# A change to a kernel

A Trainium2 kernel in raw Bass. Each change is traced through the code before it is run; then its result is given, and at the end why.

## The inputs

From the reference program:

~~~python
kernel_name = 'mk_gnn_ffn_d1_gnn_r32_be9f9b'
~~~

The reference program's inputs, by name, type and shape:

~~~text
x: float32 [96, 1024]
src: int32 [3072]
dst: int32 [3072]
edge_type_5: int32 [3072]
L0_gnn_edge_type_weights: float32 [4]
L0_gnn_wq: float32 [1024, 1024]
L0_gnn_bq: float32 [1024]
L0_gnn_wk: float32 [1024, 1024]
L0_gnn_bk: float32 [1024]
L0_gnn_wv: float32 [1024, 1024]
L0_gnn_bv: float32 [1024]
L0_gnn_wiq: float32 [1024, 1024]
L0_gnn_biq: float32 [1024]
L0_gnn_wik: float32 [1024, 1024]
L0_gnn_bik: float32 [1024]
L0_gnn_wiv: float32 [1024, 1024]
L0_gnn_biv: float32 [1024]
L0_gnn_wo: float32 [1024, 1024]
L0_gnn_bo: float32 [1024]
L0_ffn_ternary_weight: int32 [1024, 1024]
L0_ffn_bias: float32 [1024]
L0_ffn_act_scale: float32 []
~~~

## The kernel

This version passes the check below.

~~~python
from contextlib import ExitStack
import concourse.bass as bass
from concourse import mybir
ALU = mybir.AluOpType
ACT = mybir.ActivationFunctionType
AX = mybir.AxisListType
F32 = mybir.dt.float32
BF16 = mybir.dt.bfloat16
I32 = mybir.dt.int32
U32 = mybir.dt.uint32
P = 128
N = 96
F = 1024
T = F // P
W = 512
H = 16
D = F // H
HG = 4
E = 3072
EG = 64
EC = E // P
VC = 6
LAYERS = 7
PROJ = LAYERS * T
WO = 6 * T
SLOTS = 24
WAIT_FOR_X = 13
LN_EPS = 1e-5
SCALE = 1.0 / 8.0
QB = 127.0
ROUND = 1.5 * 2.0 ** 23
BIG = 3.0e38
NO_EDGE = -3.0e38
ORDER = (0, 2, 1, 3)
BIAS = 0
BO = 6 * T
FFN_BIAS = 7 * T
ETW = 8 * T
ACTS = ETW + 4
SMALL = ACTS + 1
IDENT = 0
IOTA = IDENT + P
RANK = IOTA + N
DIAG = RANK + 1
CONST = DIAG + N
VOTES_AFTER = (6, 11, 16, 21)
SCORES_AFTER = (32, 33)
ATT_TURN_AFTER = (37, 39, 41, 43)
V_TURN_FROM = 41
EXP_FROM = 33
ATT_COPY_AFTER = (38, 40, 42, 44)
FETCH_AFTER = (7, 12, 17, 22)
EARLY = 4
def gnn_ffn(nc, x_in, x_turned, small, const, edges, w_proj, w_ternary, out):
    ctx = ExitStack()
    with ctx:
        def sb(name, shape, dt=F32):
            return ctx.enter_context(nc.sbuf_tensor(name, shape, dt))
        def sem(name):
            return ctx.enter_context(nc.semaphore(name))
        slots = sb("slots", [P, SLOTS, F])
        w_bf = sb("w_bf", [P, T, F], BF16)
        small_sb = sb("small_sb", [P, SMALL])
        const_sb = sb("const_sb", [P, CONST])
        x = sb("x", [N, F])
        xn = sb("xn", [N, F])
        xn_t = sb("xn_t", [P, T, N])
        x_t = sb("x_t", [P, T, N])
        act_t = sb("act_t", [P, T, N])
        qk2 = sb("qk2", [P, 2 * T, N])
        v2_t = sb("v2_t", [P, T, N])
        v2 = sb("v2", [N, F])
        att = sb("att", [N, H, N])
        att_t = sb("att_t", [N, H, N])
        out_t = sb("out_t", [P, T, N])
        scratch = sb("scratch", [P, W], BF16)
        ln = sb("ln", [N, 16])
        warm = sb("warm", [P, 4])
        neg_max = sb("neg_max", [N, H])
        ssm = sb("ssm", [N, H])
        rsm = sb("rsm", [N, H])
        y = sb("y", [P, T, N])
        sq = sb("sq", [P, T, N])
        all_mean = sb("all_mean", [P, P])
        half_mean = sb("half_mean", [P, P])
        pivot = sb("pivot", [P, N])
        part = sb("part", [P, 3, N])
        less = sb("less", [P, 3, N])
        stat = sb("stat", [P, 8, N])
        base = sb("base", [P, T, N])
        z = sb("z", [P, T, N])
        xi_t = sb("xi_t", [P, T, N], BF16)
        scl = sb("scl", [P, 6])
        res = sb("res", [P, T, N])
        edges_sb = sb("edges_sb", [P, 3 * EC], I32)
        edges_f = sb("edges_f", [P, 3 * EC])
        typ3 = sb("typ3", [P, EC])
        lvl = sb("lvl", [P, EC])
        vote_w = sb("vote_w", [P, EC])
        src_is = sb("src_is", [P, VC, N], BF16)
        src_hot = sb("src_hot", [P, VC, N], BF16)
        dst_hot = sb("dst_hot", [P, VC, N], BF16)
        new_votes = att[:].rearrange("p (g b a) n -> p g b a n", g=4, b=2)
        winner = sb("winner", [N, 2, 2, N])
        code = sb("code", [N, N], U32)
        sixth = sb("sixth", [N, N])
        typ = sb("typ", [N, N])
        is_typ = sb("is_typ", [N, 4, N], U32)
        mask = sb("mask", [N, N])
        wsp = sb("wsp", [N, 8, 4])
        proj_ps = ctx.enter_context(nc.psum_tensor("proj_ps", [P, 2, W], F32))
        turn_ps = ctx.enter_context(nc.psum_tensor("turn_ps", [P, 2, W], F32))
        mid = ctx.enter_context(nc.psum_tensor("mid", [P, 4, W], F32))
        s_x = [sem("s_x0"), sem("s_x1")]
        s_small = sem("s_small")
        s_const = sem("s_const")
        s_edges = sem("s_edges")
        s_x_t = sem("s_x_t")
        landed = [sem(f"landed{j}") for j in range(SLOTS)]
        pool_step = sem("pool_step")
        dve_step = sem("dve_step")
        s_var = sem("s_var")
        s_std = sem("s_std")
        s_xn = sem("s_xn")
        s_xn_turned = sem("s_xn_turned")
        xn_t_first = sem("xn_t_first")
        xn_t_second = sem("xn_t_second")
        chunk_done = sem("chunk_done")
        evacuated = sem("evacuated")
        hot_is = sem("hot_is")
        hot_ready = sem("hot_ready")
        votes_done = sem("votes_done")
        votes_read = sem("votes_read")
        votes_kept = sem("votes_kept")
        s_etw = sem("s_etw")
        s_exp_w = sem("s_exp_w")
        s_scores = sem("s_scores")
        s_max = sem("s_max")
        s_exp = sem("s_exp")
        s_inv = sem("s_inv")
        s_att = sem("s_att")
        s_att_turned = sem("s_att_turned")
        s_att_t = sem("s_att_t")
        v2_turned = sem("v2_turned")
        v2_ready = sem("v2_ready")
        values_done = sem("values_done")
        out_t_ready = sem("out_t_ready")
        base_x = sem("base_x")
        y_ready = sem("y_ready")
        half_sum = sem("half_sum")
        s_pivot_ps = sem("s_pivot_ps")
        s_pivot = sem("s_pivot")
        less_ready = sem("less_ready")
        y_less = sem("y_less")
        squares = sem("squares")
        parts = sem("parts")
        s_mean_ps = sem("s_mean_ps")
        s_msq_ps = sem("s_msq_ps")
        s_mean = sem("s_mean")
        s_limit = sem("s_limit")
        base_out = sem("base_out")
        s_xi = sem("s_xi")
        wbf_pool = sem("wbf_pool")
        wbf_act = sem("wbf_act")
        s_ffn = sem("s_ffn")
        s_fin = sem("s_fin")
        s_out = sem("s_out")
        ident = const_sb[:, IDENT:IDENT + P]
        iota = const_sb[:, IOTA:IOTA + N]
        def four(ap):
            return ap.rearrange("p (t n) -> p t n", t=4)
        def column(j):
            return small_sb[:, j:j + 1]
        block = ctx.enter_context(nc.Block())
        @block.sync
        def _(sp):
            for h in range(2):
                sp.dma_start(x[:, h * W:(h + 1) * W], x_in[:, h * W:(h + 1) * W]).then_inc(s_x[h], 16)
            sp.dma_start(const_sb[:], const).then_inc(s_const, 16)
            for g in range(PROJ + T):
                if g == 2:
                    sp.dma_start(edges_sb[:], edges).then_inc(s_edges, 16)
                if g == WO:
                    sp.dma_start(x_t[:], x_turned).then_inc(s_x_t, 16)
                if g >= SLOTS:
                    sp.wait_ge(chunk_done, g - SLOTS + 1)
                if g < PROJ:
                    sp.dma_start(slots[:, g % SLOTS, :], w_proj[g // T, g % T]).then_inc(landed[g % SLOTS], 16)
                else:
                    sp.dma_start(slots[:, g % SLOTS, :].bitcast(I32),
                                 w_ternary[g - PROJ]).then_inc(landed[g % SLOTS], 16)
            sp.wait_ge(s_fin, 1)
            sp.dma_start(out[:, 0:EARLY, :], res[:, 0:EARLY, :]).then_inc(s_out, 16)
            sp.wait_ge(s_fin, 1 + T - EARLY)
            sp.dma_start(out[:, EARLY:T, :], res[:, EARLY:T, :]).then_inc(s_out, 16)
            sp.wait_ge(s_out, 32)
        @block.gpsimd
        def _(pool):
            steps = [0]
            def step(ins):
                steps[0] += 1
                ins.then_inc(pool_step, 1)
                pool.wait_ge(pool_step, steps[0])
            nc.gpsimd.memset(scratch[:], 0.0)
            nc.gpsimd.memset(winner[:], 0.0)
            nc.gpsimd.memset(mask[:], NO_EDGE)
            nc.gpsimd.memset(half_mean[:], 2.0 / F)
            step(nc.gpsimd.memset(all_mean[:], 1.0 / F))
            pool.wait_ge(s_edges, 16)
            step(nc.gpsimd.tensor_copy(edges_f[:], edges_sb[:]))
            etype = edges_f[:, 2 * EC:3 * EC]
            nc.gpsimd.tensor_scalar(typ3[:], etype, 4.0, 0.5, ALU.is_equal, ALU.mult)
            nc.gpsimd.tensor_scalar(lvl[:], etype, 0.0, 2.5, ALU.is_equal, ALU.mult)
            step(nc.gpsimd.tensor_scalar(vote_w[:], etype, 0.5, 0.5, ALU.mult, ALU.add))
            step(nc.gpsimd.tensor_tensor(lvl[:], lvl[:], typ3[:], ALU.add))
            step(nc.gpsimd.tensor_tensor(lvl[:], lvl[:], vote_w[:], ALU.add))
            pool.wait_ge(s_const, 16)
            step(nc.gpsimd.tensor_scalar(vote_w[:], lvl[:], const_sb[:, RANK:RANK + 1], 1.0, ALU.mult, ALU.mult))
            for i in range(4):
                pool.wait_ge(hot_is, i + 1)
                nc.gpsimd.tensor_tensor(src_hot[:], src_is[:],
                                        vote_w[:, i * VC:(i + 1) * VC].unsqueeze(2).to_broadcast([P, VC, N]),
                                        ALU.mult).then_inc(hot_ready, 1)
            for n in range(4):
                heads = slice(ORDER[n] * HG, (ORDER[n] + 1) * HG)
                pool.wait_ge(s_inv, n + 1)
                nc.gpsimd.tensor_tensor(att[:, heads, :], att[:, heads, :],
                                        rsm[:, heads].unsqueeze(2).to_broadcast([N, HG, N]),
                                        ALU.mult).then_inc(s_att, 1)
            pool.wait_ge(s_x_t, 16)
            pool.wait_ge(s_small, 16)
            nc.gpsimd.tensor_tensor(x_t[:], x_t[:], small_sb[:, BO:BO + T].unsqueeze(2).to_broadcast([P, T, N]),
                                    ALU.add).then_inc(base_x, 1)
            pool.wait_ge(s_pivot, 1)
            pool.wait_ge(base_x, 1)
            nc.gpsimd.tensor_tensor(less[:], x_t[:, 5:T, :], pivot[:].unsqueeze(1).to_broadcast([P, 3, N]),
                                    ALU.subtract).then_inc(less_ready, 1)
            step(nc.gpsimd.tensor_tensor(base[:], pivot[:].unsqueeze(1).to_broadcast([P, T, N]),
                                         small_sb[:, FFN_BIAS:FFN_BIAS + T].unsqueeze(2).to_broadcast([P, T, N]),
                                         ALU.add))
            for j in range(0, T, 2):
                g = PROJ + j
                pool.wait_ge(landed[g % SLOTS], 16 * (g // SLOTS + 1))
                nc.gpsimd.tensor_scalar(w_bf[:, j, :], slots[:, g % SLOTS, :].bitcast(I32), -1.0, 1.0, ALU.add,
                                        ALU.mult).then_inc(wbf_pool, 1)
            pool.wait_ge(y_less, 4)
            nc.gpsimd.tensor_tensor(base[:], base[:], y[:], ALU.add).then_inc(base_out, 1)
        @block.scalar
        def _(act):
            act.dma_start(small_sb[:], small).then_inc(s_small, 16)
            def evacuate(g, dst):
                act.wait_ge(chunk_done, g + 1)
                nc.scalar.activation(dst, proj_ps[:, g % 2, 0:N], ACT.Identity,
                                     bias=column(BIAS + g)).then_inc(evacuated, 1)
            def fetch_votes(i):
                act.wait_ge(votes_done, i + 1)
                act.wait_ge(votes_kept, 3 * i + 3)
                for g in (0, 2):
                    cols = 4 * N if g == 0 else 2 * N
                    nc.scalar.activation(new_votes[:, g:g + 2, :, :, :].rearrange("p g b a n -> p g (b a n)")[:, :, 0:cols],
                                         mid[0:N, g:g + 2, 0:cols], ACT.Copy).then_inc(votes_read, 1)
            def exponentials(n, first):
                act.wait_ge(s_max, n + 1)
                g = ORDER[n]
                for a in range(g * HG + first, g * HG + first + 2):
                    last = nc.scalar.activation(att[:, a, :], att[:, a, :], ACT.Exp, bias=neg_max[:, a:a + 1],
                                                accum_out=ssm[:, a:a + 1])
                if first == 2:
                    last.then_inc(s_exp, 1)
            def att_copy(n):
                g = ORDER[n]
                act.wait_ge(s_att_turned, n + 1)
                nc.scalar.activation(att_t[:, g * HG:(g + 1) * HG, :], four(mid[0:N, g, 0:4 * N]),
                                     ACT.Copy).then_inc(s_att_t, 1)
            act.wait_ge(dve_step, 1)
            nc.scalar.activation(warm[:, 1:2], warm[:, 0:1], ACT.Sqrt)
            act.wait_ge(s_var, 1)
            nc.scalar.activation(ln[:, 14:15], ln[:, 13:14], ACT.Sqrt, bias=warm[0:N, 0:1]).then_inc(s_std, 1)
            act.wait_ge(s_xn_turned, 1)
            nc.scalar.activation(xn_t[:, 0:4, :], four(turn_ps[:, 0, 0:4 * N]), ACT.Copy).then_inc(xn_t_first, 1)
            act.wait_ge(s_etw, 1)
            nc.scalar.activation(wsp[:, 1, :], wsp[:, 0, :], ACT.Exp, scale=-1.0).then_inc(s_exp_w, 1)
            act.wait_ge(s_small, 16)
            for g in range(WO):
                layer, o = g // T, g % T
                if layer % 2 == 0:
                    evacuate(g, act_t[:, o, :])
                elif layer < 5:
                    evacuate(g, qk2[:, layer // 2 * T + o, :])
                else:
                    evacuate(g, v2_t[:, o, :])
                if g in FETCH_AFTER:
                    fetch_votes(FETCH_AFTER.index(g))
                if EXP_FROM <= g < EXP_FROM + 8:
                    n, first = (g - EXP_FROM) // 2, (g - EXP_FROM) % 2 * 2
                    exponentials(n, first)
                if g in ATT_COPY_AFTER:
                    att_copy(ATT_COPY_AFTER.index(g))
            nc.scalar.activation(warm[:, 3:4], warm[:, 0:1], ACT.Sqrt)
            def convert(j):
                g = PROJ + j
                act.wait_ge(landed[g % SLOTS], 16 * (g // SLOTS + 1))
                nc.scalar.activation(w_bf[:, j, :], slots[:, g % SLOTS, :].bitcast(I32), ACT.Copy,
                                     bias=-1.0).then_inc(wbf_act, 1)
            act.wait_ge(s_pivot_ps, 1)
            nc.scalar.activation(pivot[:], turn_ps[:, 0, 0:N], ACT.Copy).then_inc(s_pivot, 1)
            act.wait_ge(y_less, 1)
            nc.scalar.activation(sq[:, 0:5, :], y[:, 0:5, :], ACT.Square).then_inc(squares, 1)
            for i in range(2):
                act.wait_ge(y_less, 2 + i)
                nc.scalar.activation(sq[:, 5 + i, :], y[:, 5 + i, :], ACT.Square).then_inc(squares, 1)
            convert(1)
            act.wait_ge(y_less, 4)
            nc.scalar.activation(sq[:, 7, :], y[:, 7, :], ACT.Square).then_inc(squares, 1)
            act.wait_ge(s_var, 2)
            nc.scalar.activation(stat[:, 4, :], stat[:, 3, :], ACT.Sqrt).then_inc(s_std, 1)
            for j in (3, 5, 7):
                convert(j)
        @block.tensor
        def _(pe):
            def keep_clock(n):
                for _ in range(n):
                    nc.tensor.matmul(mid[0:N, 3, :], scratch[:, 0:N], scratch[:], start=True, stop=True)
            pe.wait_ge(pool_step, 1)
            keep_clock(WAIT_FOR_X)
            pe.wait_ge(s_const, 16)
            for u in range(T):
                if u % 4 == 0:
                    pe.wait_ge(s_xn, u // 4 + 1)
                mm = nc.tensor.transpose(turn_ps[:, u // 4, (u % 4) * N:(u % 4 + 1) * N], xn[:, u * P:(u + 1) * P],
                                         ident[0:N, 0:N])
                if u % 4 == 3:
                    mm.then_inc(s_xn_turned, 1)
            def weights_landed(g):
                pe.wait_ge(landed[g % SLOTS], 16 * (g // SLOTS + 1))
            def product(g, k, operand):
                for c in range(0, P, D):
                    mm = nc.tensor.matmul(proj_ps[c:c + D, g % 2, 0:N], slots[:, g % SLOTS, k * P + c:k * P + c + D],
                                          operand[:, k, :], start=(k == 0), stop=(k == T - 1))
                return mm
            def project(g):
                layer, o = g // T, g % T
                weights_landed(g)
                if g >= 2:
                    pe.wait_ge(evacuated, g - 1)
                for k in range(T):
                    if g == 0 and k == 0:
                        pe.wait_ge(xn_t_first, 1)
                    if g == 0 and k == 4:
                        pe.wait_ge(xn_t_second, 1)
                    if layer % 2 == 1 and o == 0 and k == T - 1:
                        pe.wait_ge(evacuated, g)
                    mm = product(g, k, xn_t if layer % 2 == 0 else act_t)
                mm.then_inc(chunk_done, 1)
            def votes(i):
                pe.wait_ge(hot_ready, i + 1)
                if i >= 1:
                    pe.wait_ge(votes_read, 2 * i)
                for c in range(VC):
                    pair = c % 2
                    for g in range(2):
                        part_ = slice(EG * g, EG * g + EG)
                        bk = 2 * (c // 2 // 2) + g
                        col = (2 * (c // 2 % 2) + pair) * N
                        mm = nc.tensor.matmul(mid[0:N, bk, col:col + N], src_hot[part_, c, :], dst_hot[part_, c, :],
                                              start=True, stop=True)
                mm.then_inc(votes_done, 1)
            def scores(first):
                for i in range(HG):
                    for g in ORDER[first:first + 2]:
                        par, u = g // 2, (g % 2) * HG + i
                        rows = slice(D * par, D * par + D)
                        mm = nc.tensor.matmul(mid[0:N, g, i * N:(i + 1) * N], qk2[rows, u, :], qk2[rows, T + u, :],
                                              start=True, stop=True)
                        if i == HG - 1:
                            mm.then_inc(s_scores, 1)
            def att_turn(n):
                g = ORDER[n]
                pe.wait_ge(s_att, n + 1)
                for i in range(HG):
                    mm = nc.tensor.transpose(mid[0:N, g, i * N:(i + 1) * N], att[:, g * HG + i, :], ident[0:N, 0:N])
                mm.then_inc(s_att_turned, 1)
            def v_turn(u):
                pe.wait_ge(evacuated, 5 * T + u + 1)
                if u >= 2:
                    pe.wait_ge(v2_ready, u - 1)
                nc.tensor.transpose(turn_ps[0:N, u % 2, 0:P], v2_t[:, u, :], ident).then_inc(v2_turned, 1)
            def weighted_values(u):
                pe.wait_ge(v2_ready, u + 1)
                pe.wait_ge(s_att_t, 2 * (u // HG) + 2)
                if u >= 2:
                    pe.wait_ge(out_t_ready, u - 1)
                for par in range(2):
                    h = 2 * u + par
                    a = (2 * par + u // HG) * HG + u % HG
                    mm = nc.tensor.matmul(mid[D * par:D * par + D, 2 * (u % 2), 0:N], v2[:, h * D:(h + 1) * D],
                                          att_t[:, a, :], start=True, stop=True)
                mm.then_inc(values_done, 1)
            for g in range(WO):
                project(g)
                if g in VOTES_AFTER:
                    votes(VOTES_AFTER.index(g))
                if g == SCORES_AFTER[0]:
                    pe.wait_ge(evacuated, 4 * T)
                    pe.wait_ge(votes_read, 8)
                if g in SCORES_AFTER:
                    first = 2 * SCORES_AFTER.index(g)
                    scores(first)
                if g in ATT_TURN_AFTER:
                    att_turn(ATT_TURN_AFTER.index(g))
                if g >= V_TURN_FROM:
                    v_turn(g - V_TURN_FROM)
                if g >= V_TURN_FROM + 1:
                    weighted_values(g - V_TURN_FROM - 1)
            weights_landed(WO)
            pe.wait_ge(evacuated, WO - 1)
            pe.wait_ge(out_t_ready, 5)
            for k in range(5):
                product(WO, k, out_t)
            v_turn(7)
            weighted_values(6)
            weights_landed(WO + 1)
            pe.wait_ge(evacuated, WO)
            for k in range(5):
                product(WO + 1, k, out_t)
            weighted_values(7)
            pe.wait_ge(out_t_ready, 7)
            for g in (WO, WO + 1):
                for k in (5, 6):
                    product(g, k, out_t)
            pe.wait_ge(out_t_ready, 8)
            for g in (WO, WO + 1):
                product(g, 7, out_t).then_inc(chunk_done, 1)
            for g in range(WO + 2, PROJ):
                weights_landed(g)
                if g < PROJ - 1:
                    pe.wait_ge(y_ready, g - WO - 1)
                else:
                    pe.wait_ge(y_less, 2)
                for k in range(T):
                    mm = product(g, k, out_t)
                mm.then_inc(chunk_done, 1)
                if g == WO + 4:
                    pe.wait_ge(half_sum, 1)
                    nc.tensor.matmul(turn_ps[:, 0, 0:N], half_mean[:], part[:, 0, :], start=True,
                                     stop=True).then_inc(s_pivot_ps, 1)
            pe.wait_ge(parts, 2)
            nc.tensor.matmul(turn_ps[:, 1, 0:N], all_mean[:], part[:, 1, :], start=True, stop=False)
            nc.tensor.matmul(mid[:, 1, 0:N], all_mean[:], part[:, 2, :], start=True, stop=False)
            pe.wait_ge(y_less, 4)
            nc.tensor.matmul(turn_ps[:, 1, 0:N], all_mean[:], y[:, 7, :], start=False, stop=True).then_inc(s_mean_ps, 1)
            pe.wait_ge(squares, 4)
            nc.tensor.matmul(mid[:, 1, 0:N], all_mean[:], sq[:, 7, :], start=False, stop=True).then_inc(s_msq_ps, 1)
            for k in range(T):
                pe.wait_ge(s_xi, k // 4 + 1)
                for o in range(EARLY):
                    if k == 0:
                        if o % 2 == 0:
                            pe.wait_ge(wbf_pool, o // 2 + 1)
                        else:
                            pe.wait_ge(wbf_act, o // 2 + 1)
                    mm = nc.tensor.matmul(mid[:, 0, o * N:(o + 1) * N], w_bf[:, o, k * P:(k + 1) * P], xi_t[:, k, :],
                                          start=(k == 0 and o == 0), stop=(k == T - 1), skip_group_check=True)
            mm.then_inc(s_ffn, 1)
            for o in range(EARLY, T):
                if o % 2 == 0:
                    pe.wait_ge(wbf_pool, o // 2 + 1)
                else:
                    pe.wait_ge(wbf_act, o // 2 + 1)
                ps = proj_ps[:, o % 2, 0:N] if o < EARLY + 2 else mid[:, 2 + o % 2, 0:N]
                for k in range(T):
                    mm = nc.tensor.matmul(ps, w_bf[:, o, k * P:(k + 1) * P], xi_t[:, k, :], start=(k == 0),
                                          stop=(k == T - 1))
                mm.then_inc(s_ffn, 1)
        @block.vector
        def _(dve):
            steps = [0]
            def step(ins):
                steps[0] += 1
                ins.then_inc(dve_step, 1)
                dve.wait_ge(dve_step, steps[0])
            step(nc.vector.memset(warm[:], LN_EPS))
            dve.wait_ge(s_x[0], 16)
            nc.vector.bn_stats(ln[:, 0:6], x[:, 0:W])
            dve.wait_ge(s_x[1], 16)
            step(nc.vector.bn_stats(ln[:, 6:12], x[:, W:F]))
            nc.vector.bn_aggr(ln[:, 12:14], ln[:, 0:12]).then_inc(s_var, 1)
            dve.wait_ge(s_small, 16)
            step(nc.vector.tensor_scalar(wsp[:, 3, :], small_sb[0:N, ETW:ETW + 4], 0.0, None, ALU.max))
            nc.vector.scalar_tensor_tensor(out=wsp[:, 0, :], in0=wsp[:, 3, :], scalar=2.0,
                                           in1=small_sb[0:N, ETW:ETW + 4], op0=ALU.mult,
                                           op1=ALU.subtract).then_inc(s_etw, 1)
            dve.wait_ge(s_std, 1)
            step(nc.vector.reciprocal(ln[:, 15:16], ln[:, 14:15]))
            for h in range(2):
                cols = slice(h * W, (h + 1) * W)
                nc.vector.tensor_scalar(xn[:, cols], x[:, cols], ln[:, 12:13], ln[:, 15:16], ALU.subtract,
                                        ALU.mult).then_inc(s_xn, 1)
            dve.wait_ge(s_xn_turned, 2)
            nc.vector.tensor_copy(xn_t[:, 4:8, :], four(turn_ps[:, 1, 0:4 * N])).then_inc(xn_t_second, 1)
            dve.wait_ge(s_const, 16)
            dve.wait_ge(pool_step, 1)
            step(nc.vector.tensor_copy(winner[:, 0, 0, :], const_sb[0:N, DIAG:DIAG + N]))
            dve.sem_inc(votes_kept, 3)
            dve.wait_ge(pool_step, 6)
            def one_hots(i):
                if i >= 1:
                    dve.wait_ge(votes_done, i)
                nc.vector.tensor_tensor(dst_hot[:], iota.unsqueeze(1).to_broadcast([P, VC, N]),
                                        edges_f[:, EC + i * VC:EC + (i + 1) * VC].unsqueeze(2).to_broadcast([P, VC, N]),
                                        ALU.is_equal)
                nc.vector.tensor_tensor(src_is[:], iota.unsqueeze(1).to_broadcast([P, VC, N]),
                                        edges_f[:, i * VC:(i + 1) * VC].unsqueeze(2).to_broadcast([P, VC, N]),
                                        ALU.is_equal).then_inc(hot_is, 1)
            def keep_votes(i):
                dve.wait_ge(votes_read, 2 * i + 2)
                for b in range(VC // 2):
                    dve.wait_ge(votes_kept, 3 * i + b + 3)
                    dve.nop(nofuse=True)
                    new = new_votes[:, 2 * (b // 2):2 * (b // 2) + 2, b % 2, :, :]
                    nc.vector.copy_predicated(winner[:], new.bitcast(U32), new).then_inc(votes_kept, 1)
            one_hots(0)
            e, zt, zz, poly = wsp[:, 1, :], wsp[:, 5, :], wsp[:, 6, :], wsp[:, 7, :]
            dve.wait_ge(s_exp_w, 1)
            step(nc.vector.tensor_scalar(wsp[:, 2, :], e, 2.0, None, ALU.add))
            step(nc.vector.reciprocal(wsp[:, 2, :], wsp[:, 2, :]))
            step(nc.vector.tensor_tensor(zt, e, wsp[:, 2, :], ALU.mult))
            step(nc.vector.tensor_tensor(zz, zt, zt, ALU.mult))
            step(nc.vector.tensor_scalar(poly, zz, 1.0 / 15.0, None, ALU.mult))
            for n in (13.0, 11.0, 9.0, 7.0, 5.0, 3.0):
                step(nc.vector.scalar_tensor_tensor(out=poly, in0=poly, scalar=1.0 / n, in1=zz, op0=ALU.add, op1=ALU.mult))
            step(nc.vector.scalar_tensor_tensor(out=poly, in0=poly, scalar=1.0, in1=zt, op0=ALU.add, op1=ALU.mult))
            step(nc.vector.scalar_tensor_tensor(out=wsp[:, 4, :], in0=poly, scalar=2.0, in1=wsp[:, 3, :],
                                                op0=ALU.mult, op1=ALU.add))
            for i in range(1, 4):
                one_hots(i)
                keep_votes(i - 1)
            act_scale = small_sb[:, ACTS:ACTS + 1]
            step(nc.vector.tensor_scalar(scl[:, 0:1], act_scale, 1e-5, None, ALU.max))
            step(nc.vector.reciprocal(scl[:, 1:2], scl[:, 0:1]))
            step(nc.vector.tensor_tensor(scl[:, 2:3], act_scale, act_scale, ALU.is_equal))
            step(nc.vector.tensor_scalar(scl[:, 3:4], scl[:, 0:1], BIG, None, ALU.is_lt))
            step(nc.vector.tensor_scalar(scl[:, 4:5], scl[:, 0:1], BIG, None, ALU.min))
            step(nc.vector.tensor_tensor(scl[:, 4:5], scl[:, 4:5], scl[:, 3:4], ALU.mult))
            step(nc.vector.tensor_tensor(scl[:, 4:5], scl[:, 4:5], scl[:, 2:3], ALU.mult))
            keep_votes(3)
            def build_mask():
                dve.wait_ge(votes_kept, 15)
                final = winner[:, 0, 0, :]
                dve.nop(nofuse=True)
                for q in range(1, 4):
                    kept = winner[:, q % 2, q // 2, :]
                    step(nc.vector.copy_predicated(final, kept.bitcast(U32), kept))
                step(nc.vector.tensor_scalar(code[:], final.bitcast(U32), 22, None, ALU.logical_shift_right))
                step(nc.vector.tensor_scalar(sixth[:], code[:], 63.5, 1.0 / 6.0, ALU.subtract, ALU.mult))
                step(nc.vector.tensor_scalar(sixth[:], sixth[:], ROUND, ROUND, ALU.add, ALU.subtract))
                step(nc.vector.scalar_tensor_tensor(out=typ[:], in0=sixth[:], scalar=-6.0, in1=code[:],
                                                    op0=ALU.mult, op1=ALU.add))
                for t in range(4):
                    last = nc.vector.tensor_scalar(is_typ[:, t, :], typ[:], 62.0 + t, None, ALU.is_equal)
                step(last)
                for t in range(4):
                    step(nc.vector.copy_predicated(mask[:], is_typ[:, t, :], wsp[:, 4, t:t + 1].to_broadcast([N, N])))
            build_mask()
            for n in range(4):
                g = ORDER[n]
                heads = slice(g * HG, (g + 1) * HG)
                dve.wait_ge(s_scores, n + 1)
                step(nc.vector.scalar_tensor_tensor(
                    out=att[:, heads, :], in0=four(mid[0:N, g, 0:4 * N]), scalar=SCALE,
                    in1=mask[:].unsqueeze(1).to_broadcast([N, HG, N]), op0=ALU.mult, op1=ALU.add))
                nc.vector.tensor_reduce(neg_max[:, heads], att[:, heads, :], AX.X, ALU.max,
                                        negate=True).then_inc(s_max, 1)
            for n in range(4):
                heads = slice(ORDER[n] * HG, (ORDER[n] + 1) * HG)
                dve.wait_ge(s_exp, n + 1)
                nc.vector.reciprocal(rsm[:, heads], ssm[:, heads]).then_inc(s_inv, 1)
            def values_copy(u):
                dve.wait_ge(v2_turned, u + 1)
                nc.vector.tensor_copy(v2[:, u * P:(u + 1) * P], turn_ps[0:N, u % 2, 0:P]).then_inc(v2_ready, 1)
            def out_copy(u):
                dve.wait_ge(values_done, u + 1)
                nc.vector.tensor_copy(out_t[:, u, :], mid[:, 2 * (u % 2), 0:N]).then_inc(out_t_ready, 1)
            values_copy(0)
            for u in range(1, T):
                values_copy(u)
                out_copy(u - 1)
            out_copy(T - 1)
            dve.wait_ge(base_x, 1)
            for o in range(5):
                dve.wait_ge(chunk_done, WO + o + 1)
                nc.vector.tensor_tensor(y[:, o, :], proj_ps[:, o % 2, 0:N], x_t[:, o, :], ALU.add).then_inc(y_ready, 1)
                if o == 3:
                    dve.wait_ge(y_ready, 4)
                    nc.vector.tensor_reduce(part[:, 0, :], y[:, 0:4, :].rearrange("p t n -> p n t"), AX.X,
                                            ALU.add).then_inc(half_sum, 1)
            dve.wait_ge(s_pivot, 1)
            dve.wait_ge(y_ready, 5)
            nc.vector.tensor_tensor(y[:, 0:5, :], y[:, 0:5, :], pivot[:].unsqueeze(1).to_broadcast([P, 5, N]),
                                    ALU.subtract).then_inc(y_less, 1)
            dve.wait_ge(less_ready, 1)
            for o in (5, 6):
                dve.wait_ge(chunk_done, WO + o + 1)
                nc.vector.tensor_tensor(y[:, o, :], proj_ps[:, o % 2, 0:N], less[:, o - 5, :],
                                        ALU.add).then_inc(y_less, 1)
            dve.wait_ge(y_less, 3)
            nc.vector.tensor_reduce(part[:, 1, :], y[:, 0:7, :].rearrange("p t n -> p n t"), AX.X,
                                    ALU.add).then_inc(parts, 1)
            dve.wait_ge(squares, 3)
            nc.vector.tensor_reduce(part[:, 2, :], sq[:, 0:7, :].rearrange("p t n -> p n t"), AX.X,
                                    ALU.add).then_inc(parts, 1)
            dve.wait_ge(chunk_done, PROJ)
            nc.vector.tensor_tensor(y[:, 7, :], proj_ps[:, 1, 0:N], less[:, 2, :], ALU.add).then_inc(y_less, 1)
            mean, mean_sq, var, bound = stat[:, 0, :], stat[:, 1, :], stat[:, 2, :], stat[:, 6, :]
            dve.wait_ge(s_mean_ps, 1)
            step(nc.vector.tensor_copy(mean, turn_ps[:, 1, 0:N]))
            step(nc.vector.tensor_tensor(mean_sq, mean, mean, ALU.mult))
            dve.wait_ge(s_msq_ps, 1)
            step(nc.vector.scalar_tensor_tensor(out=var, in0=mean_sq, scalar=-1.0, in1=mid[:, 1, 0:N], op0=ALU.mult,
                                                op1=ALU.add))
            nc.vector.tensor_scalar(stat[:, 3, :], var, 0.0, LN_EPS, ALU.max, ALU.add).then_inc(s_var, 1)
            step(nc.vector.tensor_tensor(stat[:, 5, :], var, var, ALU.is_equal))
            step(nc.vector.tensor_scalar(bound, stat[:, 5, :], QB, ROUND, ALU.mult, ALU.add))
            dve.wait_ge(s_std, 2)
            step(nc.vector.reciprocal(stat[:, 7, :], stat[:, 4, :]))
            def over_tiles(ap):
                return ap.unsqueeze(1).to_broadcast([P, 4, N])
            for h in range(2):
                tiles = slice(4 * h, 4 * h + 4)
                step(nc.vector.tensor_tensor(z[:, tiles, :], y[:, tiles, :], over_tiles(mean), ALU.subtract))
                step(nc.vector.scalar_tensor_tensor(out=z[:, tiles, :], in0=z[:, tiles, :], scalar=scl[:, 1:2],
                                                    in1=over_tiles(stat[:, 7, :]), op0=ALU.mult, op1=ALU.mult))
                step(nc.vector.scalar_tensor_tensor(out=z[:, tiles, :], in0=z[:, tiles, :], scalar=ROUND,
                                                    in1=over_tiles(bound), op0=ALU.add, op1=ALU.min))
                nc.vector.tensor_scalar(xi_t[:, tiles, :], z[:, tiles, :], ROUND - QB, ROUND, ALU.max,
                                        ALU.subtract).then_inc(s_xi, 1)
            dve.wait_ge(base_out, 1)
            dve.wait_ge(s_ffn, 1)
            nc.vector.scalar_tensor_tensor(out=res[:, 0:EARLY, :], in0=four(mid[:, 0, 0:EARLY * N]), scalar=scl[:, 4:5],
                                           in1=base[:, 0:EARLY, :], op0=ALU.mult, op1=ALU.add).then_inc(s_fin, 1)
            for o in range(EARLY, T):
                dve.wait_ge(s_ffn, o - EARLY + 2)
                ps = proj_ps[:, o % 2, 0:N] if o < EARLY + 2 else mid[:, 2 + o % 2, 0:N]
                nc.vector.scalar_tensor_tensor(out=res[:, o, :], in0=ps, scalar=scl[:, 4:5], in1=base[:, o, :],
                                               op0=ALU.mult, op1=ALU.add).then_inc(s_fin, 1)
def kernel(x, src, dst, edge_type_5, L0_gnn_edge_type_weights, L0_gnn_wq, L0_gnn_bq, L0_gnn_wk, L0_gnn_bk,
           L0_gnn_wv, L0_gnn_bv, L0_gnn_wiq, L0_gnn_biq, L0_gnn_wik, L0_gnn_bik, L0_gnn_wiv, L0_gnn_biv,
           L0_gnn_wo, L0_gnn_bo, L0_ffn_ternary_weight, L0_ffn_bias, L0_ffn_act_scale):
    import numpy as np
    import concourse.bacc as bacc
    from concourse.bass_utils import run_bass_kernel_spmd
    def chunks(w):
        return np.asarray(w).reshape(T, P, T, P).transpose(0, 3, 2, 1).reshape(T, P, F)
    def edge_columns(a):
        return np.asarray(a).reshape(2, 2, EC // 2, EG).transpose(1, 3, 2, 0).reshape(P, EC)
    small = np.empty((P, SMALL), np.float32)
    for i, b in enumerate((L0_gnn_bq, L0_gnn_biq, L0_gnn_bk, L0_gnn_bik, L0_gnn_bv, L0_gnn_biv, L0_gnn_bo, L0_ffn_bias)):
        small[:, BIAS + i * T:BIAS + (i + 1) * T] = np.asarray(b).reshape(T, P).T
    small[:, ETW:ETW + 4] = np.asarray(L0_gnn_edge_type_weights)[None, :]
    small[:, ACTS] = np.asarray(L0_ffn_act_scale)
    const = np.zeros((P, CONST), np.float32)
    const[:, IDENT:IDENT + P] = np.eye(P)
    const[:, IOTA:IOTA + N] = np.arange(N)[None, :]
    const[:, RANK] = 2.0 ** (3.0 * (np.arange(P) % EG) - 96.0)
    const[:N, DIAG:DIAG + N] = np.eye(N) * 3.0 * 2.0 ** -96
    arrays = {
        "in_x": np.asarray(x),
        "in_x_turned": np.ascontiguousarray(np.asarray(x).reshape(N, T, P).transpose(2, 1, 0)),
        "in_small": small,
        "in_const": const,
        "in_edges": np.ascontiguousarray(np.concatenate([edge_columns(a) for a in (src, dst, edge_type_5)], axis=1)),
        "in_w_proj": np.stack([chunks(w) for w in (L0_gnn_wq, L0_gnn_wiq, L0_gnn_wk, L0_gnn_wik, L0_gnn_wv,
                                                   L0_gnn_wiv, L0_gnn_wo)]),
        "in_w_ternary": np.ascontiguousarray(chunks(L0_ffn_ternary_weight)),
    }
    nc = bacc.Bacc("TRN2", target_bir_lowering=False, num_devices=1)
    aps = [nc.dram_tensor(name, a.shape, mybir.dt.from_np(a.dtype), kind="ExternalInput").ap()
           for name, a in arrays.items()]
    out = nc.dram_tensor("out", (P, T, N), F32, kind="ExternalOutput").ap()
    gnn_ffn(nc, *aps, out)
    r = run_bass_kernel_spmd(nc, [arrays], core_ids=[0])
    return r.results[0]["out"].transpose(2, 1, 0).reshape(N, F)
~~~

## The check

Each version is built for the chip and then run in the instruction-level simulator with its race detector on. The run must end, and the outputs must be finite and agree with the reference within bounds. A version can fail by a data race, a semaphore race, a deadlock, NaN or inf, wrong values, a read of memory that it has not written, or a refusal by the build. The simulator fills memory that was never written with NaN and refuses most reads of bytes that still belong to an earlier tile.

## Change 1, to the kernel above

~~~diff
--- before.py
+++ after.py
@@ -24,7 +24,7 @@
 PROJ = LAYERS * T
 WO = 6 * T
 SLOTS = 24
-WAIT_FOR_X = 13
+WAIT_FOR_X = 8
 LN_EPS = 1e-5
 SCALE = 1.0 / 8.0
 QB = 127.0
@@ -50,8 +50,11 @@
 EXP_FROM = 33
 ATT_COPY_AFTER = (38, 40, 42, 44)
 FETCH_AFTER = (7, 12, 17, 22)
+OWN_BANK = 6
+STD_AFTER = 2
+X_PIECES = (slice(0, 2), slice(2, 5), slice(5, 8))
 EARLY = 4
-def gnn_ffn(nc, x_in, x_turned, small, const, edges, w_proj, w_ternary, out):
+def gnn_ffn(nc, x_turned, small, const, edges, w_proj, w_ternary, out):
     ctx = ExitStack()
     with ctx:
         def sb(name, shape, dt=F32):
@@ -62,8 +65,12 @@
         w_bf = sb("w_bf", [P, T, F], BF16)
         small_sb = sb("small_sb", [P, SMALL])
         const_sb = sb("const_sb", [P, CONST])
-        x = sb("x", [N, F])
-        xn = sb("xn", [N, F])
+        x_less = sb("x_less", [P, T, N])
+        x_sq = sb("x_sq", [P, T, N])
+        x_pair = sb("x_pair", [P, 2, 2, N])
+        x_part = sb("x_part", [P, N])
+        x_std = sb("x_std", [P, N])
+        x_rstd = sb("x_rstd", [P, N])
         xn_t = sb("xn_t", [P, T, N])
         x_t = sb("x_t", [P, T, N])
         act_t = sb("act_t", [P, T, N])
@@ -74,7 +81,6 @@
         att_t = sb("att_t", [N, H, N])
         out_t = sb("out_t", [P, T, N])
         scratch = sb("scratch", [P, W], BF16)
-        ln = sb("ln", [N, 16])
         warm = sb("warm", [P, 4])
         neg_max = sb("neg_max", [N, H])
         ssm = sb("ssm", [N, H])
@@ -112,19 +118,25 @@
         turn_ps = ctx.enter_context(nc.psum_tensor("turn_ps", [P, 2, W], F32))
         mid = ctx.enter_context(nc.psum_tensor("mid", [P, 4, W], F32))
         s_x = [sem("s_x0"), sem("s_x1")]
+        scratch_ready = sem("scratch_ready")
+        x_pairs = sem("x_pairs")
+        s_x_mean = sem("s_x_mean")
+        less_mean = sem("less_mean")
+        x_squares = sem("x_squares")
+        s_x_part = sem("s_x_part")
+        s_x_var = sem("s_x_var")
+        s_x_std = sem("s_x_std")
+        s_x_rstd = sem("s_x_rstd")
+        scaled = sem("scaled")
+        xn_t_ready = sem("xn_t_ready")
         s_small = sem("s_small")
         s_const = sem("s_const")
         s_edges = sem("s_edges")
-        s_x_t = sem("s_x_t")
         landed = [sem(f"landed{j}") for j in range(SLOTS)]
         pool_step = sem("pool_step")
         dve_step = sem("dve_step")
         s_var = sem("s_var")
         s_std = sem("s_std")
-        s_xn = sem("s_xn")
-        s_xn_turned = sem("s_xn_turned")
-        xn_t_first = sem("xn_t_first")
-        xn_t_second = sem("xn_t_second")
         chunk_done = sem("chunk_done")
         evacuated = sem("evacuated")
         hot_is = sem("hot_is")
@@ -175,13 +187,12 @@
         @block.sync
         def _(sp):
             for h in range(2):
-                sp.dma_start(x[:, h * W:(h + 1) * W], x_in[:, h * W:(h + 1) * W]).then_inc(s_x[h], 16)
-            sp.dma_start(const_sb[:], const).then_inc(s_const, 16)
+                sp.dma_start(x_t[:, 4 * h:4 * h + 4, :], x_turned[:, 4 * h:4 * h + 4, :]).then_inc(s_x[h], 16)
             for g in range(PROJ + T):
+                if g == 1:
+                    sp.dma_start(edges_sb[:], edges).then_inc(s_edges, 16)
                 if g == 2:
-                    sp.dma_start(edges_sb[:], edges).then_inc(s_edges, 16)
-                if g == WO:
-                    sp.dma_start(x_t[:], x_turned).then_inc(s_x_t, 16)
+                    sp.dma_start(const_sb[:], const).then_inc(s_const, 16)
                 if g >= SLOTS:
                     sp.wait_ge(chunk_done, g - SLOTS + 1)
                 if g < PROJ:
@@ -201,11 +212,10 @@
                 steps[0] += 1
                 ins.then_inc(pool_step, 1)
                 pool.wait_ge(pool_step, steps[0])
-            nc.gpsimd.memset(scratch[:], 0.0)
+            step(nc.gpsimd.memset(all_mean[:], 1.0 / F))
             nc.gpsimd.memset(winner[:], 0.0)
             nc.gpsimd.memset(mask[:], NO_EDGE)
-            nc.gpsimd.memset(half_mean[:], 2.0 / F)
-            step(nc.gpsimd.memset(all_mean[:], 1.0 / F))
+            step(nc.gpsimd.memset(half_mean[:], 2.0 / F))
             pool.wait_ge(s_edges, 16)
             step(nc.gpsimd.tensor_copy(edges_f[:], edges_sb[:]))
             etype = edges_f[:, 2 * EC:3 * EC]
@@ -221,13 +231,17 @@
                 nc.gpsimd.tensor_tensor(src_hot[:], src_is[:],
                                         vote_w[:, i * VC:(i + 1) * VC].unsqueeze(2).to_broadcast([P, VC, N]),
                                         ALU.mult).then_inc(hot_ready, 1)
+                if i == 0:
+                    pool.wait_ge(s_x_rstd, 1)
+                    nc.gpsimd.tensor_tensor(xn_t[:], x_less[:], x_rstd[:].unsqueeze(1).to_broadcast([P, T, N]),
+                                            ALU.mult).then_inc(xn_t_ready, 1)
             for n in range(4):
                 heads = slice(ORDER[n] * HG, (ORDER[n] + 1) * HG)
                 pool.wait_ge(s_inv, n + 1)
                 nc.gpsimd.tensor_tensor(att[:, heads, :], att[:, heads, :],
                                         rsm[:, heads].unsqueeze(2).to_broadcast([N, HG, N]),
                                         ALU.mult).then_inc(s_att, 1)
-            pool.wait_ge(s_x_t, 16)
+            pool.wait_ge(less_mean, 3)
             pool.wait_ge(s_small, 16)
             nc.gpsimd.tensor_tensor(x_t[:], x_t[:], small_sb[:, BO:BO + T].unsqueeze(2).to_broadcast([P, T, N]),
                                     ALU.add).then_inc(base_x, 1)
@@ -249,6 +263,10 @@
         def _(act):
             act.dma_start(small_sb[:], small).then_inc(s_small, 16)
             def evacuate(g, dst):
+                if g < T:
+                    act.wait_ge(scaled, g + 1)
+                    nc.scalar.activation(dst, dst, ACT.Identity, bias=column(BIAS + g)).then_inc(evacuated, 1)
+                    return
                 act.wait_ge(chunk_done, g + 1)
                 nc.scalar.activation(dst, proj_ps[:, g % 2, 0:N], ACT.Identity,
                                      bias=column(BIAS + g)).then_inc(evacuated, 1)
@@ -274,10 +292,11 @@
                                      ACT.Copy).then_inc(s_att_t, 1)
             act.wait_ge(dve_step, 1)
             nc.scalar.activation(warm[:, 1:2], warm[:, 0:1], ACT.Sqrt)
-            act.wait_ge(s_var, 1)
-            nc.scalar.activation(ln[:, 14:15], ln[:, 13:14], ACT.Sqrt, bias=warm[0:N, 0:1]).then_inc(s_std, 1)
-            act.wait_ge(s_xn_turned, 1)
-            nc.scalar.activation(xn_t[:, 0:4, :], four(turn_ps[:, 0, 0:4 * N]), ACT.Copy).then_inc(xn_t_first, 1)
+            for i, tiles in enumerate(X_PIECES):
+                act.wait_ge(less_mean, i + 1)
+                nc.scalar.activation(x_sq[:, tiles, :], x_less[:, tiles, :], ACT.Square).then_inc(x_squares, 1)
+            act.wait_ge(s_x_var, 1)
+            nc.scalar.activation(x_std[:], turn_ps[:, 1, 0:N], ACT.Sqrt, bias=warm[:, 0:1]).then_inc(s_x_std, 1)
             act.wait_ge(s_etw, 1)
             nc.scalar.activation(wsp[:, 1, :], wsp[:, 0, :], ACT.Exp, scale=-1.0).then_inc(s_exp_w, 1)
             act.wait_ge(s_small, 16)
@@ -321,39 +340,46 @@
             def keep_clock(n):
                 for _ in range(n):
                     nc.tensor.matmul(mid[0:N, 3, :], scratch[:, 0:N], scratch[:], start=True, stop=True)
+            pe.wait_ge(scratch_ready, 1)
+            keep_clock(WAIT_FOR_X)
             pe.wait_ge(pool_step, 1)
-            keep_clock(WAIT_FOR_X)
-            pe.wait_ge(s_const, 16)
-            for u in range(T):
-                if u % 4 == 0:
-                    pe.wait_ge(s_xn, u // 4 + 1)
-                mm = nc.tensor.transpose(turn_ps[:, u // 4, (u % 4) * N:(u % 4 + 1) * N], xn[:, u * P:(u + 1) * P],
-                                         ident[0:N, 0:N])
-                if u % 4 == 3:
-                    mm.then_inc(s_xn_turned, 1)
+            for h in range(2):
+                pe.wait_ge(x_pairs, h + 1)
+                for i in range(2):
+                    mm = nc.tensor.matmul(turn_ps[:, 0, 0:N], all_mean[:], x_pair[:, h, i, :], start=(h == 0 and i == 0),
+                                          stop=(h == 1 and i == 1))
+            mm.then_inc(s_x_mean, 1)
             def weights_landed(g):
                 pe.wait_ge(landed[g % SLOTS], 16 * (g // SLOTS + 1))
             def product(g, k, operand):
+                bank = mid[:, g - 2, 0:N] if 2 <= g < OWN_BANK else proj_ps[:, g % 2, 0:N]
                 for c in range(0, P, D):
-                    mm = nc.tensor.matmul(proj_ps[c:c + D, g % 2, 0:N], slots[:, g % SLOTS, k * P + c:k * P + c + D],
+                    mm = nc.tensor.matmul(bank[c:c + D, :], slots[:, g % SLOTS, k * P + c:k * P + c + D],
                                           operand[:, k, :], start=(k == 0), stop=(k == T - 1))
                 return mm
             def project(g):
                 layer, o = g // T, g % T
                 weights_landed(g)
-                if g >= 2:
+                if OWN_BANK <= g < T:
+                    pe.wait_ge(evacuated, g - OWN_BANK + 1)
+                if g >= T:
                     pe.wait_ge(evacuated, g - 1)
+                if g == 2 * T:
+                    pe.wait_ge(xn_t_ready, 1)
                 for k in range(T):
-                    if g == 0 and k == 0:
-                        pe.wait_ge(xn_t_first, 1)
-                    if g == 0 and k == 4:
-                        pe.wait_ge(xn_t_second, 1)
+                    if g == 0 and k in (0, 2, 5):
+                        pe.wait_ge(less_mean, (0, 2, 5).index(k) + 1)
                     if layer % 2 == 1 and o == 0 and k == T - 1:
                         pe.wait_ge(evacuated, g)
-                    mm = product(g, k, xn_t if layer % 2 == 0 else act_t)
+                    mm = product(g, k, act_t if layer % 2 == 1 else x_less if layer == 0 else xn_t)
                 mm.then_inc(chunk_done, 1)
+                if g == STD_AFTER:
+                    pe.wait_ge(s_x_part, 1)
+                    nc.tensor.matmul(turn_ps[:, 1, 0:N], all_mean[:], x_part[:], start=True, stop=True).then_inc(s_x_var, 1)
             def votes(i):
                 pe.wait_ge(hot_ready, i + 1)
+                if i == 0:
+                    pe.wait_ge(evacuated, OWN_BANK)
                 if i >= 1:
                     pe.wait_ge(votes_read, 2 * i)
                 for c in range(VC):
@@ -479,30 +505,34 @@
                 steps[0] += 1
                 ins.then_inc(dve_step, 1)
                 dve.wait_ge(dve_step, steps[0])
+            nc.vector.memset(scratch[:], 0.0).then_inc(scratch_ready, 1)
             step(nc.vector.memset(warm[:], LN_EPS))
-            dve.wait_ge(s_x[0], 16)
-            nc.vector.bn_stats(ln[:, 0:6], x[:, 0:W])
-            dve.wait_ge(s_x[1], 16)
-            step(nc.vector.bn_stats(ln[:, 6:12], x[:, W:F]))
-            nc.vector.bn_aggr(ln[:, 12:14], ln[:, 0:12]).then_inc(s_var, 1)
+            for h in range(2):
+                dve.wait_ge(s_x[h], 16)
+                nc.vector.tensor_tensor(x_pair[:, h, :, :], x_t[:, 4 * h:4 * h + 2, :], x_t[:, 4 * h + 2:4 * h + 4, :],
+                                        ALU.add).then_inc(x_pairs, 1)
+            dve.wait_ge(s_x_mean, 1)
+            for tiles in X_PIECES:
+                count = tiles.stop - tiles.start
+                nc.vector.tensor_tensor(x_less[:, tiles, :], x_t[:, tiles, :],
+                                        turn_ps[:, 0, 0:N].unsqueeze(1).to_broadcast([P, count, N]),
+                                        ALU.subtract).then_inc(less_mean, 1)
             dve.wait_ge(s_small, 16)
             step(nc.vector.tensor_scalar(wsp[:, 3, :], small_sb[0:N, ETW:ETW + 4], 0.0, None, ALU.max))
             nc.vector.scalar_tensor_tensor(out=wsp[:, 0, :], in0=wsp[:, 3, :], scalar=2.0,
                                            in1=small_sb[0:N, ETW:ETW + 4], op0=ALU.mult,
                                            op1=ALU.subtract).then_inc(s_etw, 1)
-            dve.wait_ge(s_std, 1)
-            step(nc.vector.reciprocal(ln[:, 15:16], ln[:, 14:15]))
-            for h in range(2):
-                cols = slice(h * W, (h + 1) * W)
-                nc.vector.tensor_scalar(xn[:, cols], x[:, cols], ln[:, 12:13], ln[:, 15:16], ALU.subtract,
-                                        ALU.mult).then_inc(s_xn, 1)
-            dve.wait_ge(s_xn_turned, 2)
-            nc.vector.tensor_copy(xn_t[:, 4:8, :], four(turn_ps[:, 1, 0:4 * N])).then_inc(xn_t_second, 1)
+            dve.wait_ge(x_squares, 3)
+            nc.vector.tensor_reduce(x_part[:], x_sq[:].rearrange("p t n -> p n t"), AX.X, ALU.add).then_inc(s_x_part, 1)
             dve.wait_ge(s_const, 16)
-            dve.wait_ge(pool_step, 1)
+            dve.wait_ge(pool_step, 2)
             step(nc.vector.tensor_copy(winner[:, 0, 0, :], const_sb[0:N, DIAG:DIAG + N]))
             dve.sem_inc(votes_kept, 3)
-            dve.wait_ge(pool_step, 6)
+            dve.wait_ge(pool_step, 7)
+            def scale_columns(g):
+                dve.wait_ge(chunk_done, g + 1)
+                bank = mid[:, g - 2, 0:N] if 2 <= g < OWN_BANK else proj_ps[:, g % 2, 0:N]
+                nc.vector.tensor_tensor(act_t[:, g, :], bank, x_rstd[:], ALU.mult).then_inc(scaled, 1)
             def one_hots(i):
                 if i >= 1:
                     dve.wait_ge(votes_done, i)
@@ -519,7 +549,14 @@
                     dve.nop(nofuse=True)
                     new = new_votes[:, 2 * (b // 2):2 * (b // 2) + 2, b % 2, :, :]
                     nc.vector.copy_predicated(winner[:], new.bitcast(U32), new).then_inc(votes_kept, 1)
+            dve.wait_ge(s_x_std, 1)
+            nc.vector.reciprocal(x_rstd[:], x_std[:]).then_inc(s_x_rstd, 1)
+            dve.wait_ge(s_x_rstd, 1)
+            for g in range(4):
+                scale_columns(g)
             one_hots(0)
+            for g in range(4, T):
+                scale_columns(g)
             e, zt, zz, poly = wsp[:, 1, :], wsp[:, 5, :], wsp[:, 6, :], wsp[:, 7, :]
             dve.wait_ge(s_exp_w, 1)
             step(nc.vector.tensor_scalar(wsp[:, 2, :], e, 2.0, None, ALU.add))
@@ -664,7 +701,6 @@
     const[:, RANK] = 2.0 ** (3.0 * (np.arange(P) % EG) - 96.0)
     const[:N, DIAG:DIAG + N] = np.eye(N) * 3.0 * 2.0 ** -96
     arrays = {
-        "in_x": np.asarray(x),
         "in_x_turned": np.ascontiguousarray(np.asarray(x).reshape(N, T, P).transpose(2, 1, 0)),
         "in_small": small,
         "in_const": const,
~~~

### Trace

1. The hunks, in the diff's order.
- Constants: `WAIT_FOR_X` 13 to 8; new `OWN_BANK = 6`, `STD_AFTER = 2`, `X_PIECES`; `x_in` leaves the signature.
- SBUF: `x`, `xn`, `ln` go; `x_less`, `x_sq`, `x_pair`, `x_part`, `x_std`, `x_rstd` come.
- Semaphores: eleven come, `s_x_t`, `s_xn`, `s_xn_turned`, `xn_t_first`, `xn_t_second` go; `s_var` and `s_std` stay.
- sync: `x_t` loads first in two halves; edges at g=1, const at g=2.
- gpsimd: `all_mean` is its own step, `half_mean` another; `xn_t` is computed after the first `src_hot`; `less_mean` replaces `s_x_t`.
- scalar: layer 0 evacuation becomes an in-place bias on `act_t`; the LN square root and turned copy are replaced by squares and `x_std`.
- tensor: the transposes become mean matmuls in `turn_ps` bank 0; g=2..5 use `mid` banks 0..3; a variance matmul goes to `turn_ps` bank 1; votes get a new wait.
- vector: bn_stats/bn_aggr and the `xn` code go; pairs, `x_less`, the `x_part` reduce, reciprocal and `scale_columns` come; `pool_step` waits become 2 and 7.
- host: `in_x` goes.

2. Arguments. `arrays` is now x_turned, small, const, edges, w_proj, w_ternary, and the signature has the same six before `out`. This matches.

3. Space. Removed: 4096+4096+64 = 8256 bytes per partition. Added: 3072+3072+1536+3·384 = 8832. Growth is 576 bytes. The total is near 197,000 bytes against about 212,992 usable, so it fits. PSUM remains 2+2+4 = 8 banks. Semaphores stay below the 256 on the core, of which some are reserved.

4. Pool counts. The steps are `all_mean` 1, `half_mean` 2, `edges_f` 3, the first `vote_w` 4, `lvl` 5, `lvl` 6, the last `vote_w` 7. The vector wait of 2 covers the `winner` memset, which precedes `half_mean`, and `dve.wait_ge(pool_step, 7)` covers all of `vote_w` and `edges_f`. The tensor wait of 1 now covers `all_mean`. `scratch` is written by vector and guarded by `scratch_ready`. The counts agree.

5. Mean path. For h=0, `x_pair[:, 0]` sums tiles 0,1 with 2,3 after `s_x[0]` reaches 16; h=1 does the same for 4..7 after `s_x[1]`. Four matmuls with `all_mean` of 1/1024 accumulate in `turn_ps` bank 0, start only on the first, and give the mean on every partition. Vector waits `s_x_mean`, then reads one PSUM operand with a broadcast, which is legal: the Trainium skill's PSUM page limits a VectorE instruction to one PSUM tensor input. The pieces 0:2, 2:5, 5:8 raise `less_mean` to 3. Project(0) waits 1, 2, 3 at k=0, 2, 5. Each tile is written before its read.

6. Variance path. Scalar squares each piece, `x_squares` reaches 3, vector reduces over tiles into `x_part`, and tensor after g=2 waits `s_x_part` and writes `turn_ps` bank 1. Scalar takes the root with bias `warm[:, 0:1]`, which holds LN_EPS after `dve_step` 1. Vector's wait on `s_x_std` precedes the reciprocal, and its own wait on `s_x_rstd` precedes the reads. Does tensor wait in a circle? Projects 0..2 need only weights and `less_mean`, so no. The product commutes with the per-column factor `x_rstd`, since n is the free column, and the bias is added afterwards, so the values are right.

7. Banks in layer 0. g=0,1 use `proj_ps` 0,1; g=2..5 use `mid` 0..3; g=6 waits `evacuated` 1 and rewrites bank 0; g=7 waits 2 and rewrites bank 1. `evacuated` 1 follows `scaled` 1, hence vector's read of bank 0. g=8 waits 7, covering g=6. The `keep_clock` output in `mid` bank 3 precedes g=5 on the same in-order matmul stream and g=5 starts with start=True. Votes(0), after g=6, write `mid` banks 0..3 and wait `evacuated` 6, which covers the vector reads of g=2..5. No bank conflict is found.

8. Could votes(0) deadlock? `hot_ready` 1 needs one_hots(0), which follows scale_columns(0..3), needing `chunk_done` 4. `evacuated` 6 needs scale_columns(4) and (5), needing `chunk_done` 6. Both were reached before votes(0). Scale_columns(7) needs project(7), which follows votes(0) and needs nothing later. It closes.

9. `xn_t`. Pool waits `hot_is` 1 and then `s_x_rstd`, both met before votes. Its increment `xn_t_ready` is awaited at g=16 before the first read of `xn_t`. g=32 also reads it and follows on the same queue. `x_less` was complete through `less_mean`, the squares and `x_part` before `s_x_rstd`. Closed.

10. `x_t` in place. Pool waits `less_mean` 3. That increment comes from the last vector read, and the pair reads precede it through `x_pairs` and `s_x_mean`. Both DMA halves were awaited by vector earlier. Closed.

11. `act_t`. Vector writes tile g, raises `scaled` to g+1, scalar adds bias and raises `evacuated`; project(8) waits `evacuated` 7, then 8 at k=7. Closed.

12. Waits that went with the removed blocks. The removed increments include `nc.vector.bn_aggr(...).then_inc(s_var, 1)` and the scalar `nc.scalar.activation(ln[:, 14:15], ...).then_inc(s_std, 1)`. Who else raises these? Before the change, `s_var` reached 1 from bn_aggr and 2 from `nc.vector.tensor_scalar(stat[:, 3, :], var, 0.0, LN_EPS, ...).then_inc(s_var, 1)`. Now only the latter remains, so the maximum is 1. New code uses `s_x_var`, a different semaphore.

13. Is the later wait lowered? The scalar block near its end has `act.wait_ge(s_var, 2)` before `nc.scalar.activation(stat[:, 4, :], stat[:, 3, :], ACT.Sqrt).then_inc(s_std, 1)`. That stretch is in no hunk: the hunk before it ends with new lines 19 ahead of old, and the next is headed 321 to 340, again 19, so nothing between was altered. Scalar therefore waits for 2 while `s_var` stops at 1. It never issues the root.

14. Vector likewise has `dve.wait_ge(s_std, 2)`, unchanged. The only remaining `s_std` increment is the root behind scalar's blocked wait. Even if it ran, `s_std` would be 1. Vector never makes `x_rstd`'s final-norm counterpart `stat[:, 7, :]`, so `s_xi` stays 0, tensor stops at `pe.wait_ge(s_xi, 1)`, `s_fin` stays 0 and sync stops at `sp.wait_ge(s_fin, 1)`. Pool can finish.

15. Weighing. The new accesses in layer 0, the mean and the votes all close, and no race precedes the end phase. The starved waits on `s_var` 2 and `s_std` 2 are met on every schedule. The forecast is a hang in the final normalisation.

Verdict before the run: it deadlocks (chance of passing: 2 in 100).

### Result

The version deadlocked.

~~~text
DeadlockException: Deadlock detected!
simulate(): machine quiescent with 18 timeline(s) still parked — deadlock:
  core 0 I-1600: parked on SemWait { wait: SyncWait { sync_type: semaphore, id: 178, ant_name: Some("s_xi"), wait_mode: sem_ge_imm, wait_value: Some(1), wait_reg: None }, receive_overhead_ns: 12 }
  core 0 I-161: parked on SemWait { wait: SyncWait { sync_type: semaphore, id: 182, ant_name: Some("s_fin"), wait_mode: sem_ge_imm, wait_value: Some(1), wait_reg: None }, receive_overhead_ns: 0 }
  core 0 I-1941: parked on SemWait { wait: SyncWait { sync_type: semaphore, id: 143, ant_name: Some("s_std"), wait_mode: sem_ge_imm, wait_value: Some(2), wait_reg: None }, receive_overhead_ns: 7 }
[cut]
~~~

## Trying a fix

Steps 12 to 14 found this fault. The message has `s_std` parked at 2, `s_xi` at 1 and `s_fin` at 1. Each of `s_var` and `s_std` keeps one increment, so scalar's wait on `s_var` and vector's wait on `s_std` must both ask for 1.

~~~diff
--- before.py
+++ after.py
@@ -332,5 +332,5 @@
             act.wait_ge(y_less, 4)
             nc.scalar.activation(sq[:, 7, :], y[:, 7, :], ACT.Square).then_inc(squares, 1)
-            act.wait_ge(s_var, 2)
+            act.wait_ge(s_var, 1)
             nc.scalar.activation(stat[:, 4, :], stat[:, 3, :], ACT.Sqrt).then_inc(s_std, 1)
             for j in (3, 5, 7):
@@ -659,5 +659,5 @@
             step(nc.vector.tensor_tensor(stat[:, 5, :], var, var, ALU.is_equal))
             step(nc.vector.tensor_scalar(bound, stat[:, 5, :], QB, ROUND, ALU.mult, ALU.add))
-            dve.wait_ge(s_std, 2)
+            dve.wait_ge(s_std, 1)
             step(nc.vector.reciprocal(stat[:, 7, :], stat[:, 4, :]))
             def over_tiles(ap):
~~~

The only `s_var` increment now follows the write of `stat[:, 3, :]`, and the only `s_std` increment follows the root into `stat[:, 4, :]`, so waits for 1 still guard exactly those reads. No space or other count changes. The risk is a second fault in the final stretch that the deadlock hid, but the `x_t`, `pivot`, `less` and `y` handshakes there keep their counts, and `x_t` is rewritten only after `less_mean` 3. A pass is likely. Chance of passing: 93 in 100.

The patched version passed the check.

The run confirms that both waits now end and that the rest of the final stretch is clean under the race detector; the patched version was not run on a chip. The patch cures the fault. Each lowered wait still stands behind the one write that it guards, so no order is added or lost, and nothing that the change set out to do is given up. No other wait on `s_var` or `s_std` is left to mend.

## Why change 1 failed

The deciding rule, from the code, is that a wait for 2 cannot be met by one increment of 1. Before the change, `bn_aggr` and the `ln` root supplied the first count of each semaphore, and the final normalisation the second. The replacement counts on `s_x_var` and `s_x_std` instead. A chip would hang too (not run); the Trainium skill's page on debugging hangs lists unsatisfiable semaphore waits as a cause.

The trace in hindsight. The forecast was right. Steps 12 to 14 decided it and hold: a count of the remaining increments, set against waits that no hunk shows. The recount agrees with the 576 bytes of growth, the total near 197,000, the seven Pool steps up to the last `vote_w` (the step that writes `base` is an eighth, which no wait outside Pool counts) and the eleven new semaphores.

Step 13 used the equal offset of 19 between two hunk headers to show that scalar's wait was unaltered. The patch confirms it, since it found `act.wait_ge(s_var, 2)` and `dve.wait_ge(s_std, 2)` in the failing version. The failing run reached the final normalisation, which agrees with step 8 that `votes(0)` does not block. The pass of the patched version bears out step 15, that the new accesses in layer 0, the mean and the votes close.

To carry over. When a change removes or renames an instruction that increments a counting semaphore, list every remaining increment of that semaphore and compare the total with each later absolute wait, including waits outside the diff.
